# Three-buffer one-hot lookup with per-engine hardware loops, products moved into the Gram PSUM banks, and the second W1 half added by DMA

A Trainium2 kernel in raw Bass, reviewed for correctness before it was run.

## The reference

~~~python
import numpy as np
import jax
import jax.numpy as jnp
def _softmax(x, axis=-1):
    return jax.nn.softmax(x, axis=axis)
def _gelu(x):
    return jax.nn.gelu(x, approximate=True)
def _silu(x):
    return jax.nn.silu(x)
def _sigmoid(x):
    return jax.nn.sigmoid(x)
def _layernorm(x, axis=-1, eps=1e-05):
    m = jnp.mean(x, axis=axis, keepdims=True)
    v = jnp.var(x, axis=axis, keepdims=True)
    return (x - m) / jnp.sqrt(v + eps)
def _scatter_add(tgt, idx, src, axis=0):
    return tgt.at[idx].add(src)
def _segment_sum(src, seg, n):
    return jax.ops.segment_sum(src, seg, n)
kernel_name = 'mk_dlrm_tower_d1_rec_r8_ea749c'
def setup_inputs(seed: int=0):
    np.random.seed(seed)
    _w = jnp.asarray
    def _rec_inputs():
        import jax
        import jax.numpy as jnp
        _tk = jax.random.key(seed)
        ids = jnp.stack([jax.random.randint(jax.random.fold_in(_tk, 200 + f), (512,), 0, v, jnp.int32) for f, v in enumerate([125000, 1000, 12500, 1250, 1250, 1250, 12500, 1000, 1000, 12500, 12500, 1250, 1000, 12500, 12500, 1000, 1250, 1250, 1000, 1000, 12500, 1250, 1000, 12500, 1000, 1250])], axis=1)
        tbl_0 = 0.05 * jax.random.normal(jax.random.fold_in(_tk, 500 + 0), (125000, 128), jnp.float32)
        tbl_1 = 0.05 * jax.random.normal(jax.random.fold_in(_tk, 500 + 1), (1000, 128), jnp.float32)
        tbl_2 = 0.05 * jax.random.normal(jax.random.fold_in(_tk, 500 + 2), (12500, 128), jnp.float32)
        tbl_3 = 0.05 * jax.random.normal(jax.random.fold_in(_tk, 500 + 3), (1250, 128), jnp.float32)
        tbl_4 = 0.05 * jax.random.normal(jax.random.fold_in(_tk, 500 + 4), (1250, 128), jnp.float32)
        tbl_5 = 0.05 * jax.random.normal(jax.random.fold_in(_tk, 500 + 5), (1250, 128), jnp.float32)
        tbl_6 = 0.05 * jax.random.normal(jax.random.fold_in(_tk, 500 + 6), (12500, 128), jnp.float32)
        tbl_7 = 0.05 * jax.random.normal(jax.random.fold_in(_tk, 500 + 7), (1000, 128), jnp.float32)
        tbl_8 = 0.05 * jax.random.normal(jax.random.fold_in(_tk, 500 + 8), (1000, 128), jnp.float32)
        tbl_9 = 0.05 * jax.random.normal(jax.random.fold_in(_tk, 500 + 9), (12500, 128), jnp.float32)
        tbl_10 = 0.05 * jax.random.normal(jax.random.fold_in(_tk, 500 + 10), (12500, 128), jnp.float32)
        tbl_11 = 0.05 * jax.random.normal(jax.random.fold_in(_tk, 500 + 11), (1250, 128), jnp.float32)
        tbl_12 = 0.05 * jax.random.normal(jax.random.fold_in(_tk, 500 + 12), (1000, 128), jnp.float32)
        tbl_13 = 0.05 * jax.random.normal(jax.random.fold_in(_tk, 500 + 13), (12500, 128), jnp.float32)
        tbl_14 = 0.05 * jax.random.normal(jax.random.fold_in(_tk, 500 + 14), (12500, 128), jnp.float32)
        tbl_15 = 0.05 * jax.random.normal(jax.random.fold_in(_tk, 500 + 15), (1000, 128), jnp.float32)
        tbl_16 = 0.05 * jax.random.normal(jax.random.fold_in(_tk, 500 + 16), (1250, 128), jnp.float32)
        tbl_17 = 0.05 * jax.random.normal(jax.random.fold_in(_tk, 500 + 17), (1250, 128), jnp.float32)
        tbl_18 = 0.05 * jax.random.normal(jax.random.fold_in(_tk, 500 + 18), (1000, 128), jnp.float32)
        tbl_19 = 0.05 * jax.random.normal(jax.random.fold_in(_tk, 500 + 19), (1000, 128), jnp.float32)
        tbl_20 = 0.05 * jax.random.normal(jax.random.fold_in(_tk, 500 + 20), (12500, 128), jnp.float32)
        tbl_21 = 0.05 * jax.random.normal(jax.random.fold_in(_tk, 500 + 21), (1250, 128), jnp.float32)
        tbl_22 = 0.05 * jax.random.normal(jax.random.fold_in(_tk, 500 + 22), (1000, 128), jnp.float32)
        tbl_23 = 0.05 * jax.random.normal(jax.random.fold_in(_tk, 500 + 23), (12500, 128), jnp.float32)
        tbl_24 = 0.05 * jax.random.normal(jax.random.fold_in(_tk, 500 + 24), (1000, 128), jnp.float32)
        tbl_25 = 0.05 * jax.random.normal(jax.random.fold_in(_tk, 500 + 25), (1250, 128), jnp.float32)
        _rk = jax.random.fold_in(_tk, 7)
        r_dense_output = -0.000520686 + 1.00062 * jax.random.normal(jax.random.fold_in(_rk, 101), (512, 128), jnp.float32)
        W_top1 = 0.0405887 * jax.random.normal(jax.random.fold_in(_tk, 801), (607, 512), jnp.float32)
        W_top2 = 0.0441942 * jax.random.normal(jax.random.fold_in(_tk, 802), (512, 256), jnp.float32)
        W_top3 = 0.0625 * jax.random.normal(jax.random.fold_in(_tk, 803), (256, 1), jnp.float32)
        b_top1 = jnp.zeros((512,), jnp.float32)
        b_top2 = jnp.zeros((256,), jnp.float32)
        return (r_dense_output, ids, tbl_0, tbl_1, tbl_2, tbl_3, tbl_4, tbl_5, tbl_6, tbl_7, tbl_8, tbl_9, tbl_10, tbl_11, tbl_12, tbl_13, tbl_14, tbl_15, tbl_16, tbl_17, tbl_18, tbl_19, tbl_20, tbl_21, tbl_22, tbl_23, tbl_24, tbl_25, W_top1, b_top1, W_top2, b_top2, W_top3)
    r_dense_output, ids, tbl_0, tbl_1, tbl_2, tbl_3, tbl_4, tbl_5, tbl_6, tbl_7, tbl_8, tbl_9, tbl_10, tbl_11, tbl_12, tbl_13, tbl_14, tbl_15, tbl_16, tbl_17, tbl_18, tbl_19, tbl_20, tbl_21, tbl_22, tbl_23, tbl_24, tbl_25, W_top1, b_top1, W_top2, b_top2, W_top3 = _rec_inputs()
    def _L0_rec_setup():
        import jax, jax.numpy as jnp
        import numpy as np
        B, NUM_SPARSE, D = (2048, 26, 128)
        key = jax.random.key(seed)
        k1, k2 = jax.random.split(key)
        dense_output = jax.random.normal(k1, (B, D), dtype=jnp.float32)
        embeddings = jax.random.normal(k2, (B, NUM_SPARSE, D), dtype=jnp.float32)
        return {'dense_output': dense_output, 'embeddings': embeddings}
    _L0_rec_all = _L0_rec_setup()
    _L0_rec_in = {k: v for k, v in _L0_rec_all.items() if k in ()}
    del _L0_rec_all
    return {'r_dense_output': r_dense_output, 'ids': ids, 'tbl_0': tbl_0, 'tbl_1': tbl_1, 'tbl_2': tbl_2, 'tbl_3': tbl_3, 'tbl_4': tbl_4, 'tbl_5': tbl_5, 'tbl_6': tbl_6, 'tbl_7': tbl_7, 'tbl_8': tbl_8, 'tbl_9': tbl_9, 'tbl_10': tbl_10, 'tbl_11': tbl_11, 'tbl_12': tbl_12, 'tbl_13': tbl_13, 'tbl_14': tbl_14, 'tbl_15': tbl_15, 'tbl_16': tbl_16, 'tbl_17': tbl_17, 'tbl_18': tbl_18, 'tbl_19': tbl_19, 'tbl_20': tbl_20, 'tbl_21': tbl_21, 'tbl_22': tbl_22, 'tbl_23': tbl_23, 'tbl_24': tbl_24, 'tbl_25': tbl_25, 'W_top1': W_top1, 'b_top1': b_top1, 'W_top2': W_top2, 'b_top2': b_top2, 'W_top3': W_top3}
def reference(r_dense_output, ids, tbl_0, tbl_1, tbl_2, tbl_3, tbl_4, tbl_5, tbl_6, tbl_7, tbl_8, tbl_9, tbl_10, tbl_11, tbl_12, tbl_13, tbl_14, tbl_15, tbl_16, tbl_17, tbl_18, tbl_19, tbl_20, tbl_21, tbl_22, tbl_23, tbl_24, tbl_25, W_top1, b_top1, W_top2, b_top2, W_top3):
    import jax
    import jax.numpy as jnp
    def _L0_rec_ref(dense_output, embeddings):
        import jax, jax.numpy as jnp
        import numpy as np
        B, NUM_SPARSE, D = (2048, 26, 128)
        combined = jnp.concatenate([dense_output[:, None, :], embeddings], axis=1)
        interactions = jnp.einsum('bfd,bgd->bfg', combined, combined)
        F = combined.shape[1]
        iu, ju = jnp.triu_indices(F, k=1)
        interactions_flat = interactions[:, iu, ju]
        return jnp.concatenate([dense_output, interactions_flat], axis=1)
    e = jnp.stack([tbl_0[ids[:, 0]], tbl_1[ids[:, 1]], tbl_2[ids[:, 2]], tbl_3[ids[:, 3]], tbl_4[ids[:, 4]], tbl_5[ids[:, 5]], tbl_6[ids[:, 6]], tbl_7[ids[:, 7]], tbl_8[ids[:, 8]], tbl_9[ids[:, 9]], tbl_10[ids[:, 10]], tbl_11[ids[:, 11]], tbl_12[ids[:, 12]], tbl_13[ids[:, 13]], tbl_14[ids[:, 14]], tbl_15[ids[:, 15]], tbl_16[ids[:, 16]], tbl_17[ids[:, 17]], tbl_18[ids[:, 18]], tbl_19[ids[:, 19]], tbl_20[ids[:, 20]], tbl_21[ids[:, 21]], tbl_22[ids[:, 22]], tbl_23[ids[:, 23]], tbl_24[ids[:, 24]], tbl_25[ids[:, 25]]], axis=1)
    z = _L0_rec_ref(r_dense_output, e)
    z = z.reshape(z.shape[0], -1)
    h = jnp.concatenate([z, r_dense_output], axis=1)
    h = jnp.maximum(h @ W_top1 + b_top1, 0.0)
    h = jnp.maximum(h @ W_top2 + b_top2, 0.0)
    y = h @ W_top3
    return y
_drawn_inputs = setup_inputs
def setup_inputs(seed=0):
    import zlib
    import numpy as np
    out = dict(_drawn_inputs(seed))
    spreads = {'b_top1': (0.0, 0.1), 'b_top2': (0.0, 0.1)}
    factors = {}
    for name, (base, spread) in spreads.items():
        noise = np.random.default_rng([zlib.crc32(name.encode()), seed]).standard_normal(out[name].shape)
        drawn = base * np.exp(spread * noise) if base else spread * noise
        out[name] = jnp.asarray(drawn.astype(out[name].dtype))
    for name, factor in factors.items():
        out[name] = (out[name] * factor).astype(out[name].dtype)
    return out
~~~

## The kernel before

This version passed the check below.

~~~python
from contextlib import ExitStack
import concourse.bass as bass
import numpy as np
from concourse import mybir
F32 = mybir.dt.float32
F32R = mybir.dt.float32r
I32 = mybir.dt.int32
ALU = mybir.AluOpType
ACT = mybir.ActivationFunctionType
P = 128
BATCH = 512
D = 128
TABLES = 26
NEURONS_1 = 512
NEURONS_2 = 256
ROWS = [125000, 1000, 12500, 1250, 1250, 1250, 12500, 1000, 1000, 12500, 12500, 1250, 1000,
        12500, 12500, 1000, 1250, 1250, 1000, 1000, 12500, 1250, 1000, 12500, 1000, 1250]
ONEHOT_ROWS = 1000
CHUNK_ROWS = 125
CHUNKS = ONEHOT_ROWS // CHUNK_ROWS
ONEHOT = [f for f in range(TABLES) if ROWS[f] == ONEHOT_ROWS]
GATHERED = [f for f in range(TABLES) if f not in ONEHOT]
ROUNDS_A = len(ONEHOT) // 2
DVE_CHUNKS = 6
ACT_CHUNKS = CHUNKS - DVE_CHUNKS
TABLE_CUT = 112
TURN_AFTER = 3
TILES = BATCH // P
FIXED = 1 + len(ONEHOT)
SLOTS = 1 + TABLES
STRIP = 32
HALF = SLOTS // 2
BLOCKS = HALF + 1
KTILES = 4
BLOCKS_OF_STRIP = [len(range(q, BLOCKS, 4)) for q in range(4)]
GROUPS = [GATHERED[i:i + 4] for i in range(0, len(GATHERED), 4)]
EARLY_GROUPS = 3
UNITS = 4
PER_BANK = 16
NT_1 = NEURONS_1 // P
NT_2 = NEURONS_2 // P
def feature_of_slot():
    return [0] + [1 + f for f in ONEHOT] + [1 + f for f in GATHERED]
def dense_places():
    free = []
    for kt in range(KTILES):
        for q in range(4):
            first = SLOTS if 4 * kt + q < BLOCKS else 0
            free += [(kt, STRIP * q + r) for r in range(first, STRIP)]
    return free[:D]
def pair_places():
    feature = feature_of_slot()
    places = []
    for i in range(BLOCKS):
        kt, q = divmod(i, 4)
        for r in range(SLOTS):
            if i + 1 <= r <= i + HALF:
                if i < HALF:
                    places.append((kt, STRIP * q + r, feature[r], feature[i], True))
            elif r != i:
                places.append((kt, STRIP * q + r, feature[r], feature[i + HALF], False))
    assert len({frozenset(x[2:4]) for x in places}) == len(places) == SLOTS * (SLOTS - 1) // 2
    return places
def tower(nc, ids_gathered, ids_onehot, small_tables, tables, dense_t, dense_rows, w1_first, w1_second,
          w2, consts, params, pair_mask, out):
    with ExitStack() as ctx:
        def sb(name, shape, dt=F32):
            return ctx.enter_context(nc.sbuf_tensor(name, shape, dt))
        def psum(name, shape):
            return ctx.enter_context(nc.psum_tensor(name, shape, F32))
        def sem(name):
            return ctx.enter_context(nc.semaphore(name))
        def sem2(name):
            return [sem(f"{name}_{b}") for b in "ab"]
        ids_sb = sb("ids_sb", [P, TILES, len(GATHERED)], I32)
        rows = sb("rows", [P, TILES, len(GATHERED), D])
        table_raw = sb("table_raw", [CHUNK_ROWS, 2, CHUNKS, D])
        table_hi = sb("table_hi", [CHUNK_ROWS, 2, CHUNKS, D], F32R)
        table_lo = sb("table_lo", [CHUNK_ROWS, 2, CHUNKS, D], F32R)
        ids_bc = sb("ids_bc", [CHUNK_ROWS, 2, BATCH], I32)
        distance = sb("distance", [CHUNK_ROWS, 2, ACT_CHUNKS, BATCH])
        onehot = [sb(f"onehot_{b}", [CHUNK_ROWS, CHUNKS, BATCH], F32R) for b in "ab"]
        fixed_t = sb("fixed_t", [P, FIXED, BATCH])
        feats = [sb(f"feats_{b}", [P, P * SLOTS]) for b in "ab"]
        z = sb("z", [P, TILES, KTILES, P])
        w1 = sb("w1", [P, KTILES, NEURONS_1])
        w1_more = sb("w1_more", [P, KTILES, NEURONS_1])
        w2_sb = sb("w2_sb", [P, NT_1, NEURONS_2])
        const_sb = sb("const_sb", [P, P + 2 * CHUNKS])
        param_sb = sb("param_sb", [P, NT_1 + 2 * NT_2])
        mask_sb = sb("mask_sb", [P, KTILES], I32)
        h1 = sb("h1", [P, NT_1, P])
        h2 = sb("h2", [P, NT_2, P])
        y_row = sb("y_row", [1, BATCH])
        warm_up = sb("warm_up", [1, 2])
        identity = const_sb[:, 0:P]
        row_id = const_sb[0:CHUNK_ROWS, P:P + CHUNKS]
        minus_row_id = const_sb[0:CHUNK_ROWS, P + CHUNKS:P + 2 * CHUNKS]
        b1_sb = param_sb[:, 0:NT_1]
        b2_sb = param_sb[:, NT_1:NT_1 + NT_2]
        w3_sb = param_sb[:, NT_1 + NT_2:NT_1 + 2 * NT_2]
        gram = psum("gram", [P, 4, 512])
        turned = [psum(f"turned_{i}", [P, 4, P]) for i in range(2)]
        layer2 = [psum(f"layer2_{i}", [P, 512]) for i in range(2)]
        ids_loaded = sem("ids_loaded")
        consts_loaded = sem("consts_loaded")
        dense_loaded = sem("dense_loaded")
        mask_loaded = sem("mask_loaded")
        params_loaded = sem("params_loaded")
        w1_loaded = sem("w1_loaded")
        w2_loaded = sem("w2_loaded")
        z_dense = sem("z_dense")
        w1_summed = sem("w1_summed")
        warm_up_set = sem("warm_up_set")
        table_loaded = sem2("table_loaded")
        ids_bc_loaded = sem2("ids_bc_loaded")
        hi_done = sem2("hi_done")
        lo_done = sem2("lo_done")
        dve_onehot = sem2("dve_onehot")
        act_distance = sem2("act_distance")
        act_onehot = sem2("act_onehot")
        product_done = sem2("product_done")
        product_copied = sem2("product_copied")
        rows_landed = [[sem(f"rows_{t}_{g}") for g in range(len(GROUPS))] for t in range(TILES)]
        turned_full = sem("turned_full")
        turned_read = sem("turned_read")
        feats_fixed = sem("feats_fixed")
        gram_unit = sem("gram_unit")
        z_copied = sem("z_copied")
        z_merged = sem("z_merged")
        layer1_done = sem("layer1_done")
        h1_act = sem("h1_act")
        h1_dve = sem("h1_dve")
        layer2_done = sem("layer2_done")
        h2_act = sem("h2_act")
        h2_dve = sem("h2_dve")
        y_done = sem("y_done")
        y_copied = sem("y_copied")
        out_stored = sem("out_stored")
        wait_carrier = sem("wait_carrier")
        def slots(t, first, count):
            return feats[t % 2][:, :].rearrange("p (s f) -> p f s", f=SLOTS)[:, first:first + count, :]
        def column_view(t, q, j, first_col):
            b = t % 2
            cols = gram[STRIP * j:STRIP * j + SLOTS, 2 * b:2 * b + 2, 0:PER_BANK * SLOTS]
            last = first_col + q + 4 * (BLOCKS_OF_STRIP[q] - 1)
            return cols.rearrange("p k (s c) -> p c k s", c=SLOTS)[:, first_col + q:last + 1:4]
        def z_view(t, q, j):
            dst = z[STRIP * q:STRIP * q + SLOTS, t, 0:BLOCKS_OF_STRIP[q], 32 * j:32 * j + 32]
            return dst.rearrange("p c (k s) -> p c k s", k=2)
        def layer1_out(t, n):
            return gram[:, 2 * (t % 2) + n // 2, (n % 2) * P:(n % 2 + 1) * P]
        block = ctx.enter_context(nc.Block())
        @block.sync
        def _(sp):
            sp.dma_start(ids_sb[:, :, :], ids_gathered).then_inc(ids_loaded, 16)
            def load_table(v, b):
                sp.wait_ge(lo_done[b], v + 1)
                table = small_tables[2*v+b:2*v+b+1].rearrange("o (p c) d -> (o p) c d", c=CHUNKS)
                sp.dma_start(table_raw[0:TABLE_CUT, b], table[0:TABLE_CUT]).then_inc(table_loaded[b], 16)
                sp.dma_start(table_raw[TABLE_CUT:, b], table[TABLE_CUT:]).then_inc(table_loaded[b], 16)
                sp.wait_ge(dve_onehot[b], v * DVE_CHUNKS + DVE_CHUNKS)
                sp.sem_inc(wait_carrier, 1)
                sp.wait_ge(act_onehot[b], v * ACT_CHUNKS + ACT_CHUNKS)
                ids = ids_onehot[2*v+b:2*v+b+1, :].to_broadcast([CHUNK_ROWS, BATCH])
                sp.dma_start(ids_bc[:, b, :], ids).then_inc(ids_bc_loaded[b], 16)
            load_table(0, 0)
            sp.dma_start(const_sb[:, :], consts).then_inc(consts_loaded, 16)
            load_table(0, 1)
            for v in range(1, ROUNDS_A):
                load_table(v, 0)
                load_table(v, 1)
            load_table(ROUNDS_A, 0)
            sp.dma_start(fixed_t[:, 0, :], dense_t).then_inc(dense_loaded, 16)
            sp.dma_start(mask_sb[:, :], pair_mask).then_inc(mask_loaded, 16)
            sp.dma_start(w1[:, :, :], w1_first).then_inc(w1_loaded, 16)
            sp.dma_start(w1_more[:, :, :], w1_second).then_inc(w1_loaded, 16)
            sp.dma_start(z[:, :, :, :], dense_rows).then_inc(z_dense, 16)
            sp.dma_start(param_sb[:, :], params).then_inc(params_loaded, 16)
            sp.dma_start(w2_sb[:, :, :], w2).then_inc(w2_loaded, 16)
            sp.wait_ge(y_copied, TILES)
            sp.dma_start(out, y_row[:, :]).then_inc(out_stored, 16)
            sp.wait_ge(out_stored, 16)
        @block.gpsimd
        def _(pool):
            pool.wait_ge(ids_loaded, 16)
            for t in range(TILES):
                for g, group in enumerate(GROUPS):
                    for f in group:
                        n = GATHERED.index(f)
                        pool.indirect_dma_start(
                            rows[:, t, n, :], None, tables[f],
                            bass.IndirectOffsetOnAxis(ap=ids_sb[:, t, n:n + 1], axis=0),
                        ).then_inc(rows_landed[t][g], 16)
        @block.tensor
        def _(pe):
            for b in range(2):
                pe.sem_inc(product_done[b], 1)
            def product(v, b):
                pe.wait_ge(product_copied[b], v + 1)
                pe.wait_ge(hi_done[b], v + 1)
                for c in range(CHUNKS):
                    if c < DVE_CHUNKS:
                        pe.wait_ge(dve_onehot[b], v * DVE_CHUNKS + DVE_CHUNKS + c + 1)
                    else:
                        pe.wait_ge(act_onehot[b], v * ACT_CHUNKS + ACT_CHUNKS + c - DVE_CHUNKS + 1)
                    pe.matmul(layer2[b][:, :], table_hi[:, b, c, :], onehot[b][:, c, :],
                              start=(c == 0), stop=False)
                pe.wait_ge(lo_done[b], v + 2)
                for c in range(CHUNKS):
                    last = pe.matmul(layer2[b][:, :], table_lo[:, b, c, :], onehot[b][:, c, :],
                                     start=False, stop=(c == CHUNKS - 1))
                last.then_inc(product_done[b], 1)
            def transposes(t, groups):
                for g in groups:
                    n = t * len(GROUPS) + g
                    pe.wait_ge(rows_landed[t][g], 16 * len(GROUPS[g]))
                    if n >= 2:
                        pe.wait_ge(turned_read, n - 1)
                    for k, f in enumerate(GROUPS[g]):
                        last = pe.transpose(turned[n % 2][:, k, :], rows[:, t, GATHERED.index(f), :], identity)
                    last.then_inc(turned_full, 1)
            def pairs(t):
                pe.wait_ge(feats_fixed, (4 if t < 2 else t + 3))
                pe.wait_ge(turned_read, (t + 1) * len(GROUPS))
                if t >= 2:
                    pe.wait_ge(h1_act, (t - 1) * NT_1 // 2)
                    pe.wait_ge(h1_dve, (t - 1) * NT_1 // 2)
                for j in range(UNITS):
                    for k in range(2):
                        for i in range(PER_BANK):
                            sample = 32 * j + PER_BANK * k + i
                            vectors = feats[t % 2][:, sample * SLOTS:(sample + 1) * SLOTS]
                            last = pe.matmul(
                                gram[STRIP * j:STRIP * j + SLOTS, 2 * (t % 2) + k, i * SLOTS:(i + 1) * SLOTS],
                                vectors, vectors, start=True, stop=True)
                    last.then_inc(gram_unit, 1)
            def first_layer(t):
                pe.wait_ge(z_merged, (t + 1) * UNITS)
                if t == 0:
                    pe.wait_ge(w1_summed, 1)
                for n in range(NT_1):
                    for kt in range(KTILES):
                        last = pe.matmul(layer1_out(t, n), w1[:, kt, n * P:(n + 1) * P], z[:, t, kt, :],
                                         start=(kt == 0), stop=(kt == KTILES - 1))
                    if n % 2:
                        last.then_inc(layer1_done, 1)
            def second_layer(t):
                if t == 0:
                    pe.wait_ge(w2_loaded, 16)
                    for b in range(2):
                        pe.wait_ge(product_copied[b], len(ONEHOT[b::2]) + 1)
                else:
                    pe.wait_ge(y_copied, t)
                for n in range(NT_1):
                    pe.wait_ge((h1_act, h1_dve)[n % 2], t * (NT_1 // 2) + n // 2 + 1)
                    for m in range(NT_2):
                        last = pe.matmul(layer2[m][:, 0:P], w2_sb[:, n, m * P:(m + 1) * P], h1[:, n, :],
                                         start=(n == 0), stop=(n == NT_1 - 1))
                        if n == NT_1 - 1:
                            last.then_inc(layer2_done, 1)
            def third_layer(t):
                pe.wait_ge(h2_act, t + 1)
                pe.wait_ge(h2_dve, t + 1)
                for m in range(NT_2):
                    last = pe.matmul(layer2[0][0:1, P:2 * P], w3_sb[:, m:m + 1], h2[:, m, :],
                                     start=(m == 0), stop=(m == NT_2 - 1))
                last.then_inc(y_done, 1)
            for v in range(0, TURN_AFTER):
                product(v, 0)
                product(v, 1)
            pe.wait_ge(consts_loaded, 16)
            transposes(0, range(len(GROUPS)))
            for k in range(2 * TURN_AFTER, len(ONEHOT)):
                product(k // 2, k % 2)
            transposes(1, range(len(GROUPS)))
            pairs(0)
            pairs(1)
            first_layer(0)
            second_layer(0)
            first_layer(1)
            third_layer(0)
            second_layer(1)
            transposes(2, range(len(GROUPS)))
            third_layer(1)
            pairs(2)
            transposes(3, range(EARLY_GROUPS))
            first_layer(2)
            transposes(3, range(EARLY_GROUPS, len(GROUPS)))
            pairs(3)
            second_layer(2)
            third_layer(2)
            first_layer(3)
            second_layer(3)
            third_layer(3)
        @block.scalar
        def _(act):
            for b in range(2):
                act.sem_inc(act_onehot[b], ACT_CHUNKS)
                act.sem_inc(product_copied[b], 1)
            act.wait_ge(warm_up_set, 1)
            act.activation(warm_up[0:1, 1:2], warm_up[0:1, 0:1], ACT.Copy)
            def split_and_onehot(v, b):
                act.wait_ge(product_done[b], v + 1)
                act.wait_ge(table_loaded[b], v * 32 + 32)
                act.activation(table_hi[:, b], table_raw[:, b], ACT.Copy).then_inc(hi_done[b], 1)
                act.wait_ge(consts_loaded, 16)
                act.wait_ge(ids_bc_loaded[b], v * 16 + 16)
                for k in range(ACT_CHUNKS):
                    c = DVE_CHUNKS + k
                    act.wait_ge(act_onehot[b], v * ACT_CHUNKS + ACT_CHUNKS)
                    act.activation(distance[:, b, k, :], ids_bc[:, b, :], ACT.Abs, bias=minus_row_id[:, c:c + 1]
                                   ).then_inc(act_distance[b], 1)
                for k in range(ACT_CHUNKS):
                    act.wait_ge(act_distance[b], v * ACT_CHUNKS + k + 1)
                    act.activation(onehot[b][:, DVE_CHUNKS + k, :], distance[:, b, k, :], ACT.Relu, bias=1.0,
                                   scale=-1.0).then_inc(act_onehot[b], 1)
            def copy_product(v, b):
                act.wait_ge(product_done[b], v + 2)
                act.activation(fixed_t[:, 2*v+b+1:2*v+b+2, :], layer2[b][:, :].unsqueeze(1), ACT.Copy
                               ).then_inc(product_copied[b], 1)
            def copy_turned(t, groups):
                for g in groups:
                    n = t * len(GROUPS) + g
                    if t >= 2:
                        act.wait_ge(gram_unit, (t - 1) * UNITS)
                    act.wait_ge(turned_full, n + 1)
                    first = FIXED + GATHERED.index(GROUPS[g][0])
                    act.activation(slots(t, first, len(GROUPS[g])), turned[n % 2][:, 0:len(GROUPS[g]), :], ACT.Copy
                                   ).then_inc(turned_read, 1)
            def copy_columns(t):
                for j in range(UNITS):
                    act.wait_ge(gram_unit, t * UNITS + j + 1)
                    for q in range(4):
                        last = act.activation(z_view(t, q, j), column_view(t, q, j, HALF), ACT.Copy)
                    last.then_inc(z_copied, 1)
            def relu_1(t):
                for n in range(0, NT_1, 2):
                    act.wait_ge(layer1_done, t * NT_1 // 2 + n // 2 + 1)
                    act.activation(h1[:, n, :], layer1_out(t, n), ACT.Relu, bias=b1_sb[:, n:n + 1]
                                   ).then_inc(h1_act, 1)
            def relu_2(t):
                act.wait_ge(layer2_done, t * NT_2 + 1)
                act.activation(h2[:, 0, :], layer2[0][:, 0:P], ACT.Relu, bias=b2_sb[:, 0:1]).then_inc(h2_act, 1)
            def copy_y(t):
                act.wait_ge(y_done, t + 1)
                act.activation(y_row[0:1, t * P:(t + 1) * P], layer2[0][0:1, P:2 * P], ACT.Copy).then_inc(y_copied, 1)
            split_and_onehot(0, 0)
            for v in range(0, TURN_AFTER - 1):
                split_and_onehot(v, 1)
                copy_product(v, 0)
                split_and_onehot(v + 1, 0)
                copy_product(v, 1)
            for k in range(2 * TURN_AFTER - 1, len(ONEHOT)):
                split_and_onehot(k // 2, k % 2)
                copy_product((k - 1) // 2, (k - 1) % 2)
                if k == 2 * TURN_AFTER:
                    copy_turned(0, range(len(GROUPS)))
            copy_product(len(ONEHOT) // 2, 0)
            copy_turned(1, range(len(GROUPS)))
            act.wait_ge(z_dense, 16)
            act.wait_ge(params_loaded, 16)
            copy_columns(0)
            copy_columns(1)
            relu_1(0)
            relu_2(0)
            relu_1(1)
            copy_y(0)
            relu_2(1)
            copy_turned(2, range(len(GROUPS)))
            copy_y(1)
            copy_columns(2)
            copy_turned(3, range(EARLY_GROUPS))
            relu_1(2)
            copy_turned(3, range(EARLY_GROUPS, len(GROUPS)))
            copy_columns(3)
            relu_2(2)
            copy_y(2)
            relu_1(3)
            relu_2(3)
            copy_y(3)
        @block.vector
        def _(dve):
            dve.memset(warm_up[:, :], 0.0).then_inc(warm_up_set, 1)
            for b in range(2):
                dve.sem_inc(lo_done[b], 1)
                dve.sem_inc(dve_onehot[b], DVE_CHUNKS)
            dve.wait_ge(consts_loaded, 16)
            def split_and_onehot(v, b):
                dve.wait_ge(product_done[b], v + 1)
                dve.wait_ge(ids_bc_loaded[b], v * 16 + 16)
                for c in range(DVE_CHUNKS):
                    dve.tensor_scalar(onehot[b][:, c, :], ids_bc[:, b, :], row_id[:, c:c + 1], None, ALU.is_equal
                                      ).then_inc(dve_onehot[b], 1)
                dve.wait_ge(hi_done[b], v + 1)
                dve.tensor_tensor(table_lo[:, b], table_raw[:, b], table_hi[:, b].bitcast(F32), ALU.subtract
                                  ).then_inc(lo_done[b], 1)
            def fixed_slots(t, first, count):
                if t >= 2:
                    dve.wait_ge(gram_unit, (t - 1) * UNITS)
                dve.tensor_copy(slots(t, first, count), fixed_t[:, first:first + count, t * P:(t + 1) * P]
                                ).then_inc(feats_fixed, 1)
            def merge_columns(t):
                for j in range(UNITS):
                    dve.wait_ge(z_copied, t * UNITS + j + 1)
                    for q in range(4):
                        mask = mask_sb[STRIP * q:STRIP * q + SLOTS, 0:BLOCKS_OF_STRIP[q]]
                        mask = mask.unsqueeze(2).unsqueeze(3).to_broadcast([SLOTS, BLOCKS_OF_STRIP[q], 2, PER_BANK])
                        last = dve.copy_predicated(z_view(t, q, j), mask, column_view(t, q, j, 0))
                    last.then_inc(z_merged, 1)
            def relu_1(t):
                for n in range(1, NT_1, 2):
                    dve.wait_ge(h1_act, t * NT_1 // 2 + n // 2 + 1)
                    dve.tensor_scalar(h1[:, n, :], layer1_out(t, n), b1_sb[:, n:n + 1], 0.0, ALU.add, ALU.max
                                      ).then_inc(h1_dve, 1)
            def relu_2(t):
                dve.wait_ge(layer2_done, t * NT_2 + 2)
                dve.tensor_scalar(h2[:, 1, :], layer2[1][:, 0:P], b2_sb[:, 1:2], 0.0, ALU.add, ALU.max
                                  ).then_inc(h2_dve, 1)
            for v in range(0, ROUNDS_A):
                split_and_onehot(v, 0)
                split_and_onehot(v, 1)
            split_and_onehot(ROUNDS_A, 0)
            dve.wait_ge(dense_loaded, 16)
            for b in range(2):
                dve.wait_ge(product_copied[b], ROUNDS_A + 1)
            fixed_slots(0, 0, FIXED - 1)
            fixed_slots(1, 0, FIXED - 1)
            dve.wait_ge(product_copied[0], ROUNDS_A + 2)
            fixed_slots(0, FIXED - 1, 1)
            fixed_slots(1, FIXED - 1, 1)
            dve.wait_ge(w1_loaded, 32)
            dve.tensor_tensor(w1[:, :, :], w1[:, :, :], w1_more[:, :, :], ALU.add).then_inc(w1_summed, 1)
            dve.wait_ge(mask_loaded, 16)
            dve.wait_ge(params_loaded, 16)
            merge_columns(0)
            fixed_slots(2, 0, FIXED)
            merge_columns(1)
            fixed_slots(3, 0, FIXED)
            relu_1(0)
            relu_2(0)
            relu_1(1)
            relu_2(1)
            merge_columns(2)
            relu_1(2)
            merge_columns(3)
            relu_2(2)
            relu_1(3)
            relu_2(3)
def weight_rows(w1):
    first = np.zeros((KTILES * P, NEURONS_1), w1.dtype)
    second = np.zeros((KTILES * P, NEURONS_1), w1.dtype)
    for kt, p, a, b, _ in pair_places():
        f, g = min(a, b), max(a, b)
        first[kt * P + p] = w1[D + f * SLOTS - f * (f + 1) // 2 + g - f - 1]
    for d, (kt, p) in enumerate(dense_places()):
        first[kt * P + p] = w1[d]
        second[kt * P + p] = w1[D + SLOTS * (SLOTS - 1) // 2 + d]
    return [np.ascontiguousarray(x.reshape(KTILES, P, NEURONS_1).transpose(1, 0, 2)) for x in (first, second)]
def dense_row_tiles(dense):
    at = np.zeros((P, TILES, KTILES, P), dense.dtype)
    for d, (kt, p) in enumerate(dense_places()):
        at[p, :, kt, :] = dense[:, d].reshape(TILES, P)
    return at
def constants():
    row = CHUNKS * np.arange(P)[:, None] + np.arange(CHUNKS)[None, :]
    return np.concatenate([np.eye(P), row, -row], axis=1).astype(np.float32)
def mask_constant():
    mask = np.zeros((P, KTILES), np.int32)
    for kt, p, _, _, rows_a in pair_places():
        mask[p, kt] = rows_a
    return mask
def kernel(**inputs):
    import concourse.bacc as bacc
    from concourse.bass_utils import run_bass_kernel_spmd
    nc = bacc.Bacc("TRN2", target_bir_lowering=False, num_devices=1)
    arrays = {}
    def feed(name, array):
        array = np.ascontiguousarray(array)
        arrays[name] = array
        return nc.dram_tensor(name, array.shape, mybir.dt.from_np(array.dtype), kind="ExternalInput").ap()
    ids = np.asarray(inputs["ids"])
    dense = np.asarray(inputs["r_dense_output"])
    w1_first, w1_second = weight_rows(np.asarray(inputs["W_top1"]))
    by_partition = ids[:, GATHERED].reshape(TILES, P, len(GATHERED)).transpose(1, 0, 2)
    params = np.concatenate([
        np.asarray(inputs["b_top1"]).reshape(NT_1, P).T,
        np.asarray(inputs["b_top2"]).reshape(NT_2, P).T,
        np.asarray(inputs["W_top3"]).reshape(NT_2, P).T,
    ], axis=1)
    out = nc.dram_tensor("out_dram", (1, BATCH), F32, kind="ExternalOutput").ap()
    tower(
        nc,
        feed("ids_gathered_dram", by_partition),
        feed("ids_onehot_dram", ids[:, ONEHOT].T),
        feed("small_tables_dram", np.stack([np.asarray(inputs[f"tbl_{f}"]) for f in ONEHOT])),
        {f: feed(f"tbl_{f}_dram", np.asarray(inputs[f"tbl_{f}"])) for f in GATHERED},
        feed("dense_t_dram", dense.T),
        feed("dense_rows_dram", dense_row_tiles(dense)),
        feed("w1_first_dram", w1_first),
        feed("w1_second_dram", w1_second),
        feed("w2_dram", np.asarray(inputs["W_top2"]).reshape(NT_1, P, NEURONS_2).transpose(1, 0, 2)),
        feed("consts_dram", constants()),
        feed("params_dram", params),
        feed("pair_mask_dram", mask_constant()),
        out,
    )
    result = run_bass_kernel_spmd(nc, [arrays], core_ids=[0])
    return result.results[0]["out_dram"].reshape(BATCH, 1)
~~~

## The change

The nine 1000-row lookups, done as one-hot matmuls, go from two buffers to three, so they form three equal rounds. Each engine can then run its rounds in a hardware loop with register-valued waits and slices. The products use three of the four `gram` banks, which are idle at that stage. The transposes of the gathered rows are spread between the last three products. To make SBUF room, `distance` becomes one shared buffer, and `w1_more` gives way to an accumulating DMA into `w1`.

~~~diff
--- before.py
+++ after.py
@@ -19,13 +19,13 @@
 CHUNK_ROWS = 125
 CHUNKS = ONEHOT_ROWS // CHUNK_ROWS
 ONEHOT = [f for f in range(TABLES) if ROWS[f] == ONEHOT_ROWS]
 GATHERED = [f for f in range(TABLES) if f not in ONEHOT]
-ROUNDS_A = len(ONEHOT) // 2
+BUFFERS = 3
+ROUNDS = len(ONEHOT) // BUFFERS
 DVE_CHUNKS = 6
 ACT_CHUNKS = CHUNKS - DVE_CHUNKS
 TABLE_CUT = 112
-TURN_AFTER = 3
 TILES = BATCH // P
 FIXED = 1 + len(ONEHOT)
 SLOTS = 1 + TABLES
 STRIP = 32
@@ -69,23 +69,22 @@
         def psum(name, shape):
             return ctx.enter_context(nc.psum_tensor(name, shape, F32))
         def sem(name):
             return ctx.enter_context(nc.semaphore(name))
-        def sem2(name):
-            return [sem(f"{name}_{b}") for b in "ab"]
+        def sem3(name):
+            return [sem(f"{name}_{b}") for b in range(BUFFERS)]
         ids_sb = sb("ids_sb", [P, TILES, len(GATHERED)], I32)
         rows = sb("rows", [P, TILES, len(GATHERED), D])
-        table_raw = sb("table_raw", [CHUNK_ROWS, 2, CHUNKS, D])
-        table_hi = sb("table_hi", [CHUNK_ROWS, 2, CHUNKS, D], F32R)
-        table_lo = sb("table_lo", [CHUNK_ROWS, 2, CHUNKS, D], F32R)
-        ids_bc = sb("ids_bc", [CHUNK_ROWS, 2, BATCH], I32)
-        distance = sb("distance", [CHUNK_ROWS, 2, ACT_CHUNKS, BATCH])
-        onehot = [sb(f"onehot_{b}", [CHUNK_ROWS, CHUNKS, BATCH], F32R) for b in "ab"]
+        table_raw = sb("table_raw", [CHUNK_ROWS, BUFFERS, CHUNKS, D])
+        table_hi = sb("table_hi", [CHUNK_ROWS, BUFFERS, CHUNKS, D], F32R)
+        table_lo = sb("table_lo", [CHUNK_ROWS, BUFFERS, CHUNKS, D], F32R)
+        ids_bc = sb("ids_bc", [CHUNK_ROWS, BUFFERS, BATCH], I32)
+        distance = sb("distance", [CHUNK_ROWS, ACT_CHUNKS, BATCH])
+        onehot = sb("onehot", [CHUNK_ROWS, BUFFERS, CHUNKS, BATCH], F32R)
         fixed_t = sb("fixed_t", [P, FIXED, BATCH])
         feats = [sb(f"feats_{b}", [P, P * SLOTS]) for b in "ab"]
         z = sb("z", [P, TILES, KTILES, P])
         w1 = sb("w1", [P, KTILES, NEURONS_1])
-        w1_more = sb("w1_more", [P, KTILES, NEURONS_1])
         w2_sb = sb("w2_sb", [P, NT_1, NEURONS_2])
         const_sb = sb("const_sb", [P, P + 2 * CHUNKS])
         param_sb = sb("param_sb", [P, NT_1 + 2 * NT_2])
         mask_sb = sb("mask_sb", [P, KTILES], I32)
@@ -111,17 +110,17 @@
         w2_loaded = sem("w2_loaded")
         z_dense = sem("z_dense")
         w1_summed = sem("w1_summed")
         warm_up_set = sem("warm_up_set")
-        table_loaded = sem2("table_loaded")
-        ids_bc_loaded = sem2("ids_bc_loaded")
-        hi_done = sem2("hi_done")
-        lo_done = sem2("lo_done")
-        dve_onehot = sem2("dve_onehot")
-        act_distance = sem2("act_distance")
-        act_onehot = sem2("act_onehot")
-        product_done = sem2("product_done")
-        product_copied = sem2("product_copied")
+        table_loaded = sem3("table_loaded")
+        ids_bc_loaded = sem3("ids_bc_loaded")
+        hi_done = sem3("hi_done")
+        lo_done = sem3("lo_done")
+        dve_onehot = sem3("dve_onehot")
+        act_distance = sem3("act_distance")
+        act_onehot = sem3("act_onehot")
+        product_done = sem3("product_done")
+        product_copied = sem3("product_copied")
         rows_landed = [[sem(f"rows_{t}_{g}") for g in range(len(GROUPS))] for t in range(TILES)]
         turned_full = sem("turned_full")
         turned_read = sem("turned_read")
         feats_fixed = sem("feats_fixed")
@@ -154,28 +153,27 @@
         @block.sync
         def _(sp):
             sp.dma_start(ids_sb[:, :, :], ids_gathered).then_inc(ids_loaded, 16)
             def load_table(v, b):
+                table = small_tables[bass.ds(BUFFERS * v + b, 1)].rearrange("o (p c) d -> (o p) c d", c=CHUNKS)
+                ids = ids_onehot[bass.ds(BUFFERS * v + b, 1), :].to_broadcast([CHUNK_ROWS, BATCH])
                 sp.wait_ge(lo_done[b], v + 1)
-                table = small_tables[2*v+b:2*v+b+1].rearrange("o (p c) d -> (o p) c d", c=CHUNKS)
                 sp.dma_start(table_raw[0:TABLE_CUT, b], table[0:TABLE_CUT]).then_inc(table_loaded[b], 16)
                 sp.dma_start(table_raw[TABLE_CUT:, b], table[TABLE_CUT:]).then_inc(table_loaded[b], 16)
                 sp.wait_ge(dve_onehot[b], v * DVE_CHUNKS + DVE_CHUNKS)
                 sp.sem_inc(wait_carrier, 1)
                 sp.wait_ge(act_onehot[b], v * ACT_CHUNKS + ACT_CHUNKS)
-                ids = ids_onehot[2*v+b:2*v+b+1, :].to_broadcast([CHUNK_ROWS, BATCH])
                 sp.dma_start(ids_bc[:, b, :], ids).then_inc(ids_bc_loaded[b], 16)
             load_table(0, 0)
             sp.dma_start(const_sb[:, :], consts).then_inc(consts_loaded, 16)
             load_table(0, 1)
-            for v in range(1, ROUNDS_A):
-                load_table(v, 0)
-                load_table(v, 1)
-            load_table(ROUNDS_A, 0)
+            load_table(0, 2)
+            with sp.Fori(1, ROUNDS) as v:
+                for b in range(BUFFERS):
+                    load_table(v, b)
             sp.dma_start(fixed_t[:, 0, :], dense_t).then_inc(dense_loaded, 16)
             sp.dma_start(mask_sb[:, :], pair_mask).then_inc(mask_loaded, 16)
             sp.dma_start(w1[:, :, :], w1_first).then_inc(w1_loaded, 16)
-            sp.dma_start(w1_more[:, :, :], w1_second).then_inc(w1_loaded, 16)
             sp.dma_start(z[:, :, :, :], dense_rows).then_inc(z_dense, 16)
             sp.dma_start(param_sb[:, :], params).then_inc(params_loaded, 16)
             sp.dma_start(w2_sb[:, :, :], w2).then_inc(w2_loaded, 16)
             sp.wait_ge(y_copied, TILES)
@@ -191,11 +189,14 @@
                         pool.indirect_dma_start(
                             rows[:, t, n, :], None, tables[f],
                             bass.IndirectOffsetOnAxis(ap=ids_sb[:, t, n:n + 1], axis=0),
                         ).then_inc(rows_landed[t][g], 16)
+                if t == 1:
+                    pool.wait_ge(w1_loaded, 16)
+                    pool.dma_start(w1[:, :, :], w1_second, accum_op=ALU.add).then_inc(w1_summed, 16)
         @block.tensor
         def _(pe):
-            for b in range(2):
+            for b in range(BUFFERS):
                 pe.sem_inc(product_done[b], 1)
             def product(v, b):
                 pe.wait_ge(product_copied[b], v + 1)
                 pe.wait_ge(hi_done[b], v + 1)
@@ -203,13 +204,13 @@
                     if c < DVE_CHUNKS:
                         pe.wait_ge(dve_onehot[b], v * DVE_CHUNKS + DVE_CHUNKS + c + 1)
                     else:
                         pe.wait_ge(act_onehot[b], v * ACT_CHUNKS + ACT_CHUNKS + c - DVE_CHUNKS + 1)
-                    pe.matmul(layer2[b][:, :], table_hi[:, b, c, :], onehot[b][:, c, :],
+                    pe.matmul(gram[:, b, :], table_hi[:, b, c, :], onehot[:, b, c, :],
                               start=(c == 0), stop=False)
                 pe.wait_ge(lo_done[b], v + 2)
                 for c in range(CHUNKS):
-                    last = pe.matmul(layer2[b][:, :], table_lo[:, b, c, :], onehot[b][:, c, :],
+                    last = pe.matmul(gram[:, b, :], table_lo[:, b, c, :], onehot[:, b, c, :],
                                      start=False, stop=(c == CHUNKS - 1))
                 last.then_inc(product_done[b], 1)
             def transposes(t, groups):
                 for g in groups:
@@ -222,9 +223,12 @@
                     last.then_inc(turned_full, 1)
             def pairs(t):
                 pe.wait_ge(feats_fixed, (4 if t < 2 else t + 3))
                 pe.wait_ge(turned_read, (t + 1) * len(GROUPS))
-                if t >= 2:
+                if t < 2:
+                    for b in range(BUFFERS):
+                        pe.wait_ge(product_copied[b], ROUNDS + 1)
+                else:
                     pe.wait_ge(h1_act, (t - 1) * NT_1 // 2)
                     pe.wait_ge(h1_dve, (t - 1) * NT_1 // 2)
                 for j in range(UNITS):
                     for k in range(2):
@@ -237,9 +241,9 @@
                     last.then_inc(gram_unit, 1)
             def first_layer(t):
                 pe.wait_ge(z_merged, (t + 1) * UNITS)
                 if t == 0:
-                    pe.wait_ge(w1_summed, 1)
+                    pe.wait_ge(w1_summed, 16)
                 for n in range(NT_1):
                     for kt in range(KTILES):
                         last = pe.matmul(layer1_out(t, n), w1[:, kt, n * P:(n + 1) * P], z[:, t, kt, :],
                                          start=(kt == 0), stop=(kt == KTILES - 1))
@@ -247,10 +251,8 @@
                         last.then_inc(layer1_done, 1)
             def second_layer(t):
                 if t == 0:
                     pe.wait_ge(w2_loaded, 16)
-                    for b in range(2):
-                        pe.wait_ge(product_copied[b], len(ONEHOT[b::2]) + 1)
                 else:
                     pe.wait_ge(y_copied, t)
                 for n in range(NT_1):
                     pe.wait_ge((h1_act, h1_dve)[n % 2], t * (NT_1 // 2) + n // 2 + 1)
@@ -265,17 +267,22 @@
                 for m in range(NT_2):
                     last = pe.matmul(layer2[0][0:1, P:2 * P], w3_sb[:, m:m + 1], h2[:, m, :],
                                      start=(m == 0), stop=(m == NT_2 - 1))
                 last.then_inc(y_done, 1)
-            for v in range(0, TURN_AFTER):
-                product(v, 0)
-                product(v, 1)
+            with pe.Fori(0, ROUNDS - 1) as v:
+                for b in range(BUFFERS):
+                    product(v, b)
             pe.wait_ge(consts_loaded, 16)
-            transposes(0, range(len(GROUPS)))
-            for k in range(2 * TURN_AFTER, len(ONEHOT)):
-                product(k // 2, k % 2)
-            transposes(1, range(len(GROUPS)))
+            transposes(0, [0, 1])
+            product(ROUNDS - 1, 0)
+            transposes(0, [2, 3])
+            product(ROUNDS - 1, 1)
+            transposes(0, [4])
+            transposes(1, [0])
+            product(ROUNDS - 1, 2)
+            transposes(1, [1, 2])
             pairs(0)
+            transposes(1, [3, 4])
             pairs(1)
             first_layer(0)
             second_layer(0)
             first_layer(1)
@@ -294,9 +301,9 @@
             second_layer(3)
             third_layer(3)
         @block.scalar
         def _(act):
-            for b in range(2):
+            for b in range(BUFFERS):
                 act.sem_inc(act_onehot[b], ACT_CHUNKS)
                 act.sem_inc(product_copied[b], 1)
             act.wait_ge(warm_up_set, 1)
             act.activation(warm_up[0:1, 1:2], warm_up[0:1, 0:1], ACT.Copy)
@@ -305,20 +312,21 @@
                 act.wait_ge(table_loaded[b], v * 32 + 32)
                 act.activation(table_hi[:, b], table_raw[:, b], ACT.Copy).then_inc(hi_done[b], 1)
                 act.wait_ge(consts_loaded, 16)
                 act.wait_ge(ids_bc_loaded[b], v * 16 + 16)
+                last_v, last_b = (v, b - 1) if b else (v - 1, BUFFERS - 1)
+                act.wait_ge(act_onehot[last_b], last_v * ACT_CHUNKS + 2 * ACT_CHUNKS)
                 for k in range(ACT_CHUNKS):
                     c = DVE_CHUNKS + k
-                    act.wait_ge(act_onehot[b], v * ACT_CHUNKS + ACT_CHUNKS)
-                    act.activation(distance[:, b, k, :], ids_bc[:, b, :], ACT.Abs, bias=minus_row_id[:, c:c + 1]
+                    act.activation(distance[:, k, :], ids_bc[:, b, :], ACT.Abs, bias=minus_row_id[:, c:c + 1]
                                    ).then_inc(act_distance[b], 1)
                 for k in range(ACT_CHUNKS):
                     act.wait_ge(act_distance[b], v * ACT_CHUNKS + k + 1)
-                    act.activation(onehot[b][:, DVE_CHUNKS + k, :], distance[:, b, k, :], ACT.Relu, bias=1.0,
+                    act.activation(onehot[:, b, DVE_CHUNKS + k, :], distance[:, k, :], ACT.Relu, bias=1.0,
                                    scale=-1.0).then_inc(act_onehot[b], 1)
             def copy_product(v, b):
                 act.wait_ge(product_done[b], v + 2)
-                act.activation(fixed_t[:, 2*v+b+1:2*v+b+2, :], layer2[b][:, :].unsqueeze(1), ACT.Copy
+                act.activation(fixed_t[:, bass.ds(BUFFERS * v + b + 1, 1), :], gram[:, b, :].unsqueeze(1), ACT.Copy
                                ).then_inc(product_copied[b], 1)
             def copy_turned(t, groups):
                 for g in groups:
                     n = t * len(GROUPS) + g
@@ -345,23 +353,29 @@
             def copy_y(t):
                 act.wait_ge(y_done, t + 1)
                 act.activation(y_row[0:1, t * P:(t + 1) * P], layer2[0][0:1, P:2 * P], ACT.Copy).then_inc(y_copied, 1)
             split_and_onehot(0, 0)
-            for v in range(0, TURN_AFTER - 1):
+            with act.Fori(0, ROUNDS - 1) as v:
                 split_and_onehot(v, 1)
                 copy_product(v, 0)
+                split_and_onehot(v, 2)
+                copy_product(v, 1)
                 split_and_onehot(v + 1, 0)
-                copy_product(v, 1)
-            for k in range(2 * TURN_AFTER - 1, len(ONEHOT)):
-                split_and_onehot(k // 2, k % 2)
-                copy_product((k - 1) // 2, (k - 1) % 2)
-                if k == 2 * TURN_AFTER:
-                    copy_turned(0, range(len(GROUPS)))
-            copy_product(len(ONEHOT) // 2, 0)
-            copy_turned(1, range(len(GROUPS)))
+                copy_product(v, 2)
+            copy_turned(0, [0, 1])
+            split_and_onehot(ROUNDS - 1, 1)
+            copy_product(ROUNDS - 1, 0)
+            copy_turned(0, [2, 3])
+            split_and_onehot(ROUNDS - 1, 2)
+            copy_product(ROUNDS - 1, 1)
+            copy_turned(0, [4])
+            copy_turned(1, [0])
+            copy_product(ROUNDS - 1, 2)
+            copy_turned(1, [1, 2])
             act.wait_ge(z_dense, 16)
             act.wait_ge(params_loaded, 16)
             copy_columns(0)
+            copy_turned(1, [3, 4])
             copy_columns(1)
             relu_1(0)
             relu_2(0)
             relu_1(1)
@@ -381,17 +395,17 @@
             copy_y(3)
         @block.vector
         def _(dve):
             dve.memset(warm_up[:, :], 0.0).then_inc(warm_up_set, 1)
-            for b in range(2):
+            for b in range(BUFFERS):
                 dve.sem_inc(lo_done[b], 1)
                 dve.sem_inc(dve_onehot[b], DVE_CHUNKS)
             dve.wait_ge(consts_loaded, 16)
             def split_and_onehot(v, b):
                 dve.wait_ge(product_done[b], v + 1)
                 dve.wait_ge(ids_bc_loaded[b], v * 16 + 16)
                 for c in range(DVE_CHUNKS):
-                    dve.tensor_scalar(onehot[b][:, c, :], ids_bc[:, b, :], row_id[:, c:c + 1], None, ALU.is_equal
+                    dve.tensor_scalar(onehot[:, b, c, :], ids_bc[:, b, :], row_id[:, c:c + 1], None, ALU.is_equal
                                       ).then_inc(dve_onehot[b], 1)
                 dve.wait_ge(hi_done[b], v + 1)
                 dve.tensor_tensor(table_lo[:, b], table_raw[:, b], table_hi[:, b].bitcast(F32), ALU.subtract
                                   ).then_inc(lo_done[b], 1)
@@ -416,22 +430,19 @@
             def relu_2(t):
                 dve.wait_ge(layer2_done, t * NT_2 + 2)
                 dve.tensor_scalar(h2[:, 1, :], layer2[1][:, 0:P], b2_sb[:, 1:2], 0.0, ALU.add, ALU.max
                                   ).then_inc(h2_dve, 1)
-            for v in range(0, ROUNDS_A):
-                split_and_onehot(v, 0)
-                split_and_onehot(v, 1)
-            split_and_onehot(ROUNDS_A, 0)
+            with dve.Fori(0, ROUNDS) as v:
+                for b in range(BUFFERS):
+                    split_and_onehot(v, b)
             dve.wait_ge(dense_loaded, 16)
-            for b in range(2):
-                dve.wait_ge(product_copied[b], ROUNDS_A + 1)
+            for b in range(BUFFERS):
+                dve.wait_ge(product_copied[b], ROUNDS + (b < BUFFERS - 1))
             fixed_slots(0, 0, FIXED - 1)
             fixed_slots(1, 0, FIXED - 1)
-            dve.wait_ge(product_copied[0], ROUNDS_A + 2)
+            dve.wait_ge(product_copied[BUFFERS - 1], ROUNDS + 1)
             fixed_slots(0, FIXED - 1, 1)
             fixed_slots(1, FIXED - 1, 1)
-            dve.wait_ge(w1_loaded, 32)
-            dve.tensor_tensor(w1[:, :, :], w1[:, :, :], w1_more[:, :, :], ALU.add).then_inc(w1_summed, 1)
             dve.wait_ge(mask_loaded, 16)
             dve.wait_ge(params_loaded, 16)
             merge_columns(0)
             fixed_slots(2, 0, FIXED)
~~~

## The check

The check is the build for the chip, then a run in the instruction-level simulator with its race detector on. The run must end, and the outputs must be finite and agree with the reference within bounds. The ways it can end:

A. it passes
B. a data race: two accesses to the same memory (SBUF, PSUM or DRAM) that nothing orders, a PSUM bank conflict among them
C. a semaphore race: a wait that different increments can meet, or an increment or clear that is not ordered with a wait and can change what the wait sees
D. deadlock or hang: instructions wait on each other for ever, whether the build finds the cycle, the simulator stops, or the run times out
E. NaN or inf turns up in an output or on the way
F. wrong values: finite, but they differ from the reference by more than the check allows
G. a read of memory that was never written or still holds another tile's data, or an access out of bounds
H. the build refuses the kernel: no space, an operand or instruction that the hardware rules do not allow, or a check of the builder such as low-precision accumulation
I. the chip stops the program with an error

## The review, before the run

**SBUF space.** Three buffers enlarge the largest tensors. Bytes per partition:
- rows 34816
- three table tensors 36864
- onehot 49152
- fixed_t 20480
- feats 27648
- ids_bc 6144
- distance 4096
- z and w1 8192 each
- the rest about 10 KB

The total is 205704. The Trainium skill's SBUF page gives about 208 KiB usable, which is 212992, so it fits with about 7 KB spare. Keeping `w1_more` would have overflowed. PSUM is still eight banks.

**Shared `distance`.** Abs of one table overwrites what Relu of the previous table reads. The order comes from `act.wait_ge(act_onehot[last_b], last_v * ACT_CHUNKS + 2 * ACT_CHUNKS)`.
- (0,0) waits `act_onehot[2] >= 2`, which the initial `sem_inc` meets.
- (0,1) waits `act_onehot[0] >= 4`, which is 2 initial plus 2.
- (v+1,0) waits `act_onehot[2] >= 2v+4`, its count after round v.
- (2,2) waits `act_onehot[1] >= 8`.

All are exact, and each after (0,0) needs both Relus done.

**The removed `act_onehot[b]` wait.** The Relu's write into `onehot` is still held by `product_done[b] >= v+1`, so PE has finished reading.

**Table buffers.** Each buffer's reuse is ordered:
- `table_raw` waits on `lo_done[b] >= v+1`; that subtract follows ACT's read through `hi_done`.
- `table_hi` and `table_lo` wait on `product_done`.
- `ids_bc` waits on `6v+6` and `2v+2`, which are the initial credit plus v rounds.
- `table_loaded` is 32 per round, against `v * 32 + 32`.

**`gram` as product bank.** Round v waits `product_copied[b] >= v+1`. `pairs(0)` and `pairs(1)` wait for `ROUNDS + 1` = 4 on all three, one initial and three copies. No copy is reading banks 0 to 2 when the pair matmuls start, and these use `start=True`. `layer2` no longer holds products, so dropping its wait is right.

**fixed_t.** Product 3v+b goes to slot 3v+b+1. DVE waits 4, 4, 3 before copying slots 0 to 8. Buffer 2's third copy fills slot 9, and DVE waits for 4 before reading it.

**Deadlock, with turned groups n = 0 to 9.**
- PE issues n=0,1, product (2,0), n=2,3, product (2,1), n=4,5, product (2,2), n=6,7, `pairs(0)`, n=8,9, `pairs(1)`.
- ACT copies n=0,1 before split (2,1), and n=2,3 after copy (2,0).
- n=4 needs `turned_read >= 3` and n=5 needs 4; the copies of n=2,3 supply both.
- n=8 and 9 need 7 and 8, which exist before `copy_columns(0)`.
- `pairs(1)` needs 10; ACT supplies it after `copy_columns(0)`, which needs only `pairs(0)`.

There is no cycle.

Inside the loops, ACT's split of (v+1,0) needs product (v,0), already issued on PE. DVE and SP use the same table order. Trips are 2 for SP, PE and ACT and 3 for DVE; with the peeled calls each makes nine.

**W1 accumulate.** SP loads `w1` (+16). Pool waits `w1_loaded >= 16` and accumulates (+16). PE waits `w1_summed >= 16`. The DMA is on the GpSimd queue, which the skill's DMA page requires for accumulate; it is fp32 to fp32. Pool blocks only after the t=0 and t=1 gathers. SP's `w1` load depends on no gather, so Pool cannot close a cycle.

**Feats and z.** `pairs(0)` reads `feats[0]` after `feats_fixed >= 4` and `turned_read >= 5`. Later `copy_turned(1, ...)` calls write `feats[1]`. The paths into `z`, `h1`, `h2` and `y_row` are unchanged.

**Numerics.** The hi/lo split and the order of each matmul sum are unchanged. The W1 sum is the same fp32 addition.

**Least trusted place.** The register-dependent forms: `small_tables[bass.ds(...)]` followed by `rearrange`, the broadcast of `ids_onehot[bass.ds(...)]`, and ACT's output at `fixed_t[:, bass.ds(...), :]`. Largest indices are 8 of 9 for the tables and, in ACT's loop, 6 of 10 for `fixed_t`, so bounds hold. The remaining risk is a builder refusal, or a race check treating the dynamic write as the whole tensor against SP's load of slot 0. Real addresses are disjoint.

Chances: A 75%, B 6%, C 4%, D 4%, E 1%, F 2%, G 2%, H 5%, I 1%.

Forecast: A.

## The result

The version passed the check.

## Why

The check passed. The ordering below is counted from the code, and every slip named was not run.

**The shared `distance`.** All nine tables now use one buffer, so Abs of one table overwrites what Relu of the previous table reads. The order comes from `act.wait_ge(act_onehot[last_b], last_v * ACT_CHUNKS + 2 * ACT_CHUNKS)`. Each buffer starts at 2 and gains 2 per round. After round `v` it stands at 2v+4, which is what the next table's wait asks for. For (0,0), `last_v` is -1 and the threshold is 2, which the initial `sem_inc` meets. The old wait looked at the table's own buffer, whose last Relus lie three tables back. Kept unchanged, it would have left only program order on ACT between the two uses.

**Products in `gram`.** A product overwrites its bank only after `pe.wait_ge(product_copied[b], v + 1)`. Before the pairs take the banks, each buffer must reach `ROUNDS + 1` = 4, one initial credit and three copies. A second chain gives the same order: DVE waits for 4, 4 and 4 before its last fixed copies, and `pairs` waits for `feats_fixed` at 4. Leaving out only the new wait in `pairs` would therefore still have left the accesses ordered. With the products out of `layer2`, the dropped wait in `second_layer(0)` has no product copy left to guard.

**`fixed_t`.** Buffer 2 fills slots 3, 6 and 9. The first DVE copies cover slots 0 to 8, so 3 suffices on buffer 2 there, and `dve.wait_ge(product_copied[BUFFERS - 1], ROUNDS + 1)` guards slot 9. Asking for only 2 on buffer 2 would have left slot 6 without a wait of its own: the waits for 4 on buffers 0 and 1 would reach its copy only through the order of ACT's instructions.

**W1.** The load and the accumulate touch the same bytes. `pool.wait_ge(w1_loaded, 16)` orders them, and PE waits for `w1_summed` at 16. Without the Pool wait, the accumulate could read bytes never written, or be overwritten by the load. The Pool wait closes no cycle. SP's last `load_table` needs work only up to round 1, and that work uses no gathered rows.

**Transposes between products.** PE and ACT use the same order of groups. Group n waits for `turned_read` at n-1. Groups 8 and 9 need 7 and 8, and ACT has supplied 8 before `copy_columns(0)`. That call needs only `pairs(0)`, which PE issues before groups 8 and 9. Had PE issued groups 8 and 9 before `pairs(0)` with ACT unchanged, they would still run, since both PSUM tiles would be free by then. Had ACT placed their copies before `copy_columns(0)` while PE kept its order, ACT would have waited for transposes that PE issues after `pairs(0)`; that too would finish, because `pairs(0)` needs nothing from those copies. This place had slack.

**Loops.** SP, PE and ACT loop twice and DVE three times. With the peeled calls each handles nine tables, in one order.

**Space.** The tensors add up to 205704 bytes per partition. `w1_more`, or a separate `distance` per buffer, would each have brought it to 213896, above 208 KiB.

**What is not settled.** The pass shows that register-valued slices and waits build and raise no report here. It does not show how the race detector resolves them, for example ACT's dynamic writes to `fixed_t` beside SP's load of slot 0. Nor does it show the exact size limit of the builder, or how near the outputs came to the bounds.

## On a chip

The order around the W1 accumulate matches the Trainium skill's DMA page, which says that an accumulating DMA must wait for the earlier DMA on the same bytes, but no chip run is shown. A simulator pass also leaves open the real timing: that page's account of software descriptor generation, and the SBUF page's account of the port shared with VectorE, leave room for the gathers and the accumulate to be slowed while VectorE works.

## The review in hindsight

The forecast was right. What decided it was counting real thresholds: the `distance` wait for four tables including the -1 start, `product_copied` at 4, 4, 3 and then 4, and the group-by-group walk of PE against ACT. The SBUF sum, 205704 bytes, also matches the shapes.

Two places were thinner than they could be. The review took the new `product_copied` wait in `pairs` as what guards the banks, and did not note that DVE's waits followed by `feats_fixed` already give the same order. It also said that keeping `w1_more` "would have overflowed"; that rests on an approximate limit exceeded by 904 bytes, and a separate `distance` per buffer would have cost exactly as much. Neither affects the forecast.

It put its least trust in the register-valued slices, and kept 5% for a refusal and 6% for a race. That was reasonable, since nothing in the code shows how the builder or the detector treats them.

## What to carry to other kernels

When several buffers are folded into one, the wait must follow the last reader of the shared buffer, which may sit under another buffer's semaphore; work out its threshold for the first trip too, where the index may be negative. When work moves to other PSUM banks, check both the old banks' dropped waits and the new banks' next user. When an add becomes an accumulating DMA, wait for the full count of the load before it and of the accumulate after it. When loops are rolled and peeled differently per engine, count the total and the order of calls on every engine.
